# A change to a kernel

A Trainium2 kernel in Tile for eight cores. Each change is traced through the code before it is run; then its result is given, and at the end why.

## The inputs

From the reference program:

~~~python
kernel_name = 'mk_xattn_seq_d2_seqx_r8_557a71'
~~~

The reference program's inputs, by name, type and shape, before any split over the cores:

~~~text
x: bfloat16 [2, 512, 160]
ctx_2048: bfloat16 [2, 154, 256]
fside_S_0: bfloat16 [512]
L0_xattn_W_q: bfloat16 [160, 160]
L0_xattn_W_k: bfloat16 [256, 160]
L0_xattn_W_v: bfloat16 [256, 160]
L0_xattn_W_k_ip: bfloat16 [256, 160]
L0_xattn_W_v_ip: bfloat16 [256, 160]
L0_xattn_W_out: bfloat16 [160, 160]
L0_xattn_b_out: bfloat16 [160]
L1_xattn_a1_wq: bfloat16 [160, 1280]
L1_xattn_a1_wk: bfloat16 [160, 1280]
L1_xattn_a1_wv: bfloat16 [160, 1280]
L1_xattn_a1_wo: bfloat16 [1280, 160]
L1_xattn_a1_bo: bfloat16 [160]
L1_xattn_a2_wq: bfloat16 [160, 1280]
L1_xattn_a2_wk: bfloat16 [256, 1280]
L1_xattn_a2_wv: bfloat16 [256, 1280]
L1_xattn_a2_wo: bfloat16 [1280, 160]
L1_xattn_a2_bo: bfloat16 [160]
L1_xattn_ff_w1: bfloat16 [160, 1280]
L1_xattn_ff_b1: bfloat16 [1280]
L1_xattn_ff_w2: bfloat16 [640, 160]
L1_xattn_ff_b2: bfloat16 [160]
L1_xattn_ln1_g: bfloat16 [160]
L1_xattn_ln1_b: bfloat16 [160]
L1_xattn_ln2_g: bfloat16 [160]
L1_xattn_ln2_b: bfloat16 [160]
L1_xattn_ln3_g: bfloat16 [160]
L1_xattn_ln3_b: bfloat16 [160]
~~~

## The kernel

This version passes the check below. Parts that the changes do not touch are left out, as marked.

~~~python
import math
import concourse.bass as bass
from concourse import mybir
BF = mybir.dt.bfloat16
F32 = mybir.dt.float32
ACTF = mybir.ActivationFunctionType
ALU = mybir.AluOpType
AX = mybir.AxisListType
GROUPS = [list(range(8))]
SHIFT = 30.0
DEN_LIMIT = 1e28
WARM0 = 2
WARM1 = 1
HEAT0 = (0, 0, 3)
HEAT2 = 1
HEAT = (1, 2, 3, 1, 2, 3)
def input_shard_spec():
    grp = ("core_b", "hbm")
    return {
        "x": ("core_a", grp, None),
        "ctx_2048": ("core_a", None, None),
        "fside_S_0": (grp,),
        "L1_xattn_a1_wq": (None, grp),
        "L1_xattn_a1_wk": (None, grp),
        "L1_xattn_a1_wv": (None, grp),
        "L1_xattn_a1_wo": (grp, None),
    }
class Kernel:
    def __init__(self, tc, ins, outs, pool, psum):
        self.tc, self.nc, self.ins, self.out = tc, tc.nc, ins, outs[0]
        self.pool, self.psum = pool, psum
        self.run_pool = None
        self.t = {}
    def sb(self, name, shape, dtype=BF):
        t = (self.run_pool or self.pool).tile(list(shape), dtype, name=name)
        self.t[name] = t
        return t
    def big(self, dtype=F32):
        n = 1024 if dtype == F32 else 2048
        return self.psum.tile([128, n], dtype, name="big", tag="big", bufs=2)
    def sm(self, dtype=F32):
        n = 512 if dtype == F32 else 1024
        return self.psum.tile([128, n], dtype, name="sm", tag="sm", bufs=2)
    def pre(self, dtype=F32):
        n = 512 if dtype == F32 else 1024
        return self.psum.tile([128, n], dtype, name="pre", tag="pre", bufs=1)
    def warm(self, n, src):
        ps = self.pre()
        for _ in range(n):
            self.nc.tensor.matmul(ps[:], self.t["fill"][:, 0:128], src, start=True, stop=True)
    def acc(self):
        return self.psum.tile([128, 512], F32, name="acc", tag="acc", bufs=1)
    def acopy(self, out, in_):
        self.nc.scalar.copy(out, in_)
    def vcopy(self, out, in_):
        self.nc.vector.tensor_copy(out=out, in_=in_)
    def gcopy(self, out, in_):
        self.nc.gpsimd.tensor_copy(out=out, in_=in_)
    def rsqrt(self, out, in_, scale, half_ln, eps=None):
        kw = {} if eps is None else dict(bias=eps)
        self.nc.scalar.activation(out=out, in_=in_, func=ACTF.Ln, scale=scale, **kw)
        self.nc.scalar.activation(out=out, in_=out, func=ACTF.Exp, scale=-0.5, bias=half_ln)
    def load(self):
        nc, sb = self.nc, self.sb
        I = lambda n: self.ins[n]
        L0 = lambda n: self.ins["L0_xattn_" + n]
        L1 = lambda n: self.ins["L1_xattn_" + n]
        k80 = lambda ap: ap.rearrange("(p k) n -> p k n", p=80)
        e128 = lambda ap: ap.rearrange("(p k) n -> p k n", p=128)
        k128 = lambda ap: ap.rearrange("(k p) n -> p k n", p=128)
        def ld(eng, name, shape, src):
            t = sb(name, shape)
            eng.dma_start(out=t[:], in_=src)
        sp, act, g = nc.sync, nc.scalar, nc.gpsimd
        ld(sp, "x", [128, 160], I("x")[0])
        ld(act, "ctx", [77, 2, 256], I("ctx_2048")[0].rearrange("(k p) e -> p k e", p=77))
        ld(sp, "W_q", [80, 2, 160], k80(L0("W_q")[:, :]))
        ld(act, "W_k", [128, 2, 160], e128(L0("W_k")[:, :]))
        ld(sp, "W_k_ip", [128, 2, 160], e128(L0("W_k_ip")[:, :]))
        ld(sp, "W_v", [128, 2, 160], e128(L0("W_v")[:, :]))
        nc.scalar.preload_act_table_set("natural_log_exp_and_others")
        ld(sp, "W_v_ip", [128, 2, 160], e128(L0("W_v_ip")[:, :]))
        ld(sp, "W_out", [80, 2, 160], k80(L0("W_out")[:, :]))
        for nm in ("wq", "wk"):
            t = sb("a1_" + nm, [80, 2, 384])
            sp.dma_start(out=t[:, :, 0:320], in_=k80(L1("a1_" + nm)[:, :]))
        ld(sp, "a1_wv", [80, 2, 320], k80(L1("a1_wv")[:, :]))
        ld(sp, "a2_wk", [128, 2, 1280], e128(L1("a2_wk")[:, :]))
        ld(sp, "a2_wv", [128, 2, 1280], e128(L1("a2_wv")[:, :]))
        t = sb("a1_wo", [128, 3, 160])
        sp.dma_start(out=t[:, 0:2, :], in_=k128(L1("a1_wo")[0:256, :]))
        nc.vector.memset(t[64:128, 2, :], 0.0)
        sp.dma_start(out=t[0:64, 2, :], in_=L1("a1_wo")[256:320, :])
        ld(sp, "a2_wq", [80, 2, 1280], k80(L1("a2_wq")[:, :]))
        ld(sp, "a2_wo", [128, 10, 160], k128(L1("a2_wo")[:, :]))
        t = sb("ff_w1", [81, 2, 1280])
        sp.dma_start(out=t[0:80], in_=k80(L1("ff_w1")[:, :]))
        sp.dma_start(out=t[80:81, 1, :], in_=L1("ff_b1")[:].unsqueeze(0))
        ld(sp, "ff_w2", [128, 5, 160], L1("ff_w2")[:, :].rearrange("(p m) n -> p m n", p=128))
    def load_small(self, part):
        nc, sb, t, g = self.nc, self.sb, self.t, self.nc.gpsimd
        L1 = lambda n: self.ins["L1_xattn_" + n]
        row = lambda ap: ap[:].unsqueeze(0)
        if part == 0:
            mask = sb("mask", [128, 1])
            g.dma_start(out=mask[:], in_=self.ins["fside_S_0"][:].unsqueeze(1))
            brow = sb("brow", [1, 4, 160])
            g.dma_start(out=brow[:, 0, :], in_=row(self.ins["L0_xattn_b_out"]))
        names = ("ln1",) if part == 0 else ("ln2", "ln3")
        for nm in names:
            gain = sb(nm + "_g", [128, 160])
            g.dma_start(out=gain[:], in_=L1(nm + "_g")[:].unsqueeze(0).broadcast_to([128, 160]))
            shift = sb(nm + "_b", [1, 160])
            g.dma_start(out=shift[:], in_=row(L1(nm + "_b")))
        if part == 1:
            for k, nm in enumerate(("a1_bo", "a2_bo", "ff_b2")):
                g.dma_start(out=t["brow"][:, k + 1, :], in_=row(L1(nm)))
    def band(self, name, shape, width, base, pattern):
        g = self.nc.gpsimd
        t = self.sb(name, shape)
        g.memset(t[:], 1.0)
        neg = [[-a, n] for a, n in pattern]
        g.affine_select(out=t[:], in_=t[:], compare_op=ALU.is_ge, fill=0.0, base=base, pattern=pattern,
                        channel_multiplier=1)
        g.affine_select(out=t[:], in_=t[:], compare_op=ALU.is_ge, fill=0.0, base=width - 1 - base, pattern=neg,
                        channel_multiplier=-1)
        return t
    def consts(self):
        nc, sb, g, v = self.nc, self.sb, self.nc.gpsimd, self.nc.vector
        fill = sb("fill", [128, 512])
        v.memset(fill[:], 0.0)
        self.pe4 = nc.tensor.partition_id() & 4
        self.warm(WARM0, fill[:])
        ones = sb("ones", [128, 128])
        v.memset(ones[:], 1.0)
        t = sb("VXA", [128, 20, 13])
        v.memset(t[:, :, 8:9], 1.0)
        zoz = sb("zoz", [1, 384])
        v.memset(zoz[:], 0.0)
        v.memset(zoz[:, 128:256], 1.0)
        zrow = sb("zrow", [1, 320])
        v.memset(zrow[:], 0.0)
        self.eps = sb("eps", [128, 1], F32)
        v.memset(self.eps[:], 1e-5)
        self.half_ln = sb("half_ln", [128, 1], F32)
        v.memset(self.half_ln[:], 10 * math.log(2.0))
        self.shift = sb("shift", [128, 1], F32)
        v.memset(self.shift[:], -SHIFT)
        ident = sb("ident", [128, 128])
        g.memset(ident[:], 0.0)
        g.affine_select(out=ident[:], in_=ident[:], compare_op=ALU.not_equal, fill=1.0, base=0,
                        pattern=[[-1, 128]], channel_multiplier=1)
        hm = self.band("hm", [128, 16], 8, 0, [[-8, 16]])
        jm = sb("jm", [128, 4], F32)
        v.tensor_reduce(out=jm[:], in_=hm[:].rearrange("p (g j) -> p j g", j=4), axis=AX.X, op=ALU.add)
        qm4 = sb("qm4", [128, 1], F32)
        v.tensor_reduce(out=qm4[:], in_=hm[:, 0::5], axis=AX.X, op=ALU.add)
        self.dve4 = v.partition_id() & 4
        self.band("b32", [128, 4], 32, 0, [[-32, 4]])
        self.band("b22", [128, 4], 22, 0, [[-32, 4]])
        self.band("m80", [80, 20], 4, 0, [[-4, 20]])
        self.band("b26", [128, 4], 26, 0, [[-32, 4]])
    def casts(self):
        sb = self.sb
        self.maskf = sb("maskf", [128, 1], F32)
        self.gcopy(self.maskf[:], self.t["mask"][:])
    def consts_late(self):
        sb, g = self.sb, self.nc.gpsimd
        t = sb("V2A", [128, 20, 65])
        g.memset(t[:, :, 64:65], 1.0)
        t = sb("V2B", [128, 5, 4, 65])
        self.gcopy(t[:, :, :, 64:65], self.t["b26"][:].unsqueeze(1).unsqueeze(3).broadcast_to([128, 5, 4, 1]))
        sb("KT2", [128, 10, 160])
        t = sb("V1", [128, 4, 5, 65])
        g.memset(t[:, :, :, 64:65], 1.0)
        t = sb("halves", [128, 128])
        for h in range(2):
            self.gcopy(t[:, 64 * h:64 * h + 64].rearrange("p (a b) -> p a b", b=4),
                       self.t["ident"][:].rearrange("p (a h b) -> p h a b", h=2, b=4)[:, h])
        t = sb("a2a_in", [128, 8, 160])
        g.memset(t[:], 0.0)
        t = sb("O1", [128, 4, 6, 64])
        g.memset(t[:, :, 5, :], 0.0)
        t = sb("nT3", [81, 2, 128])
        g.memset(t[:], 1.0)
        for nm in ("a1_wq", "a1_wk"):
            self.gcopy(self.t[nm][:, :, 320:384], self.t[nm][:, :, 256:320])
        self.load_small(1)
    def consts_safe(self):
        sb, g = self.sb, self.nc.gpsimd
        hot = sb("hot", [128, 20])
        g.memset(hot[:], 0.0)
        g.affine_select(out=hot[:], in_=hot[:], compare_op=ALU.not_equal, fill=1.0, base=0, pattern=[[-1, 20]],
                        channel_multiplier=1)
        def fold(name, shape, src):
            o = sb(name, shape, F32)
            self.nc.vector.tensor_reduce(out=o[:], in_=src, axis=AX.X, op=ALU.add)
            return o
        def rows(name, shape, src, n):
            o = sb(name, shape)
            self.gcopy(o[:], src.unsqueeze(n).broadcast_to(shape))
        fold("blk4", [128, 4], hot[:].rearrange("p (a i) -> p i a", i=4))
        rows("sel4", [128, 5, 128], fold("grp4", [128, 5], hot[:].rearrange("p (a i) -> p a i", i=4))[:], 2)
        h8 = hot[:, 0:16].rearrange("p (a i j) -> p a j i", i=4, j=2)
        lo = fold("grp8", [128, 2, 2], h8)
        sel8 = sb("sel8", [128, 3, 2, 128])
        self.gcopy(sel8[:, 0:2], lo[:].unsqueeze(3).broadcast_to([128, 2, 2, 128]))
        hi = fold("grp2", [128, 2], hot[:, 16:20].rearrange("p (i j) -> p j i", j=2))
        self.gcopy(sel8[:, 2], hi[:].unsqueeze(2).broadcast_to([128, 2, 128]))
        b8 = sb("b8", [128, 4, 2], F32)
        h2 = hot[:].rearrange("p (a j) -> p a j", j=2)
        for i in range(4):
            self.nc.vector.tensor_reduce(out=b8[:, i, :], in_=h2[:, i::4, :].rearrange("p a j -> p j a"), axis=AX.X,
                                         op=ALU.add)
        fold("blk8", [128, 4], b8[:])
        selB = sb("selB", [128, 5, 4, 32])
        g.memset(selB[:], 0.0)
        g.affine_select(out=selB[:, 0:4], in_=selB[:, 0:4], compare_op=ALU.not_equal, fill=1.0, base=0,
                        pattern=[[-1, 4], [-4, 4], [0, 32]], channel_multiplier=1)
        g.affine_select(out=selB[:, 4], in_=selB[:, 4], compare_op=ALU.not_equal, fill=1.0, base=-16,
                        pattern=[[-1, 4], [0, 32]], channel_multiplier=1)
        selB2 = sb("selB2", [128, 5, 4, 32])
        g.memset(selB2[:], 0.0)
        g.affine_select(out=selB2[:], in_=selB2[:], compare_op=ALU.not_equal, fill=1.0, base=0,
                        pattern=[[-4, 5], [-1, 4], [0, 32]], channel_multiplier=1)
        mrow = sb("mrow", [128, 128])
        g.memset(mrow[:], 0.0)
    def prep0(self):
        nc, sb, t = self.nc, self.sb, self.t
        mm = nc.tensor.matmul
        ident = t["ident"]
        pt = self.sm(BF)
        for k in range(2):
            nc.tensor.transpose(pt[0:80, 128 * k:128 * k + 128], t["x"][:, k::2], ident[:])
        xT = sb("xT", [80, 2, 128])
        self.vcopy(xT[:].rearrange("p a b -> p (a b)"), pt[0:80, 0:256])
        ps = self.sm()
        for e in range(2):
            o = ps[:, 164 * e:164 * e + 164]
            c0 = t["ctx"][:, 0, e::2]
            c1 = t["ctx"][:, 1, e::2]
            mm(o[:, 4:81], c0, ident[0:77, 0:77], start=True, stop=True)
            mm(o[:, 81:154], c1, ident[0:77, 0:73], start=True, stop=True)
            mm(o[:, 0:4], c1, ident[0:77, 73:77], start=True, stop=True)
            mm(o[:, 154:164], c1, ident[0:77, 63:73], start=True, stop=True)
        cT = sb("ctxT", [128, 2, 164])
        self.acopy(cT[:].rearrange("p e c -> p (e c)"), ps[:, 0:328])
        sq = sb("sq", [128, 2, 4])
        psQ = self.big()
        for kc in range(2):
            mm(psQ[:, 0:128], t["W_q"][:, kc, 0:128], xT[:, kc, :], start=kc == 0, stop=kc == 1)
        self.idle(WARM1)
        KT = sb("KT", [128, 2, 164])
        psK = self.big()
        for o, w, a, b in ((0, "W_k", 4, 164), (160, "W_k_ip", 0, 4)):
            for kc in range(2):
                mm(psK[:, o:o + b - a], t[w][:, kc, 0:128], cT[:, kc, a:b], start=kc == 0, stop=kc == 1)
        self.acopy(KT[:, 0, :], psK[:, 0:164])
        QM = sb("QM", [128, 4, 128])
        QM4 = sb("QM4", [128, 128])
        QX = sb("QX", [32, 4, 128])
        bq = lambda ps, P, n: ps[0:P, 0:128].unsqueeze(1).broadcast_to([P, n, 128])
        bj = lambda P, n: t["jm"][0:P, 0:n].unsqueeze(2).broadcast_to([P, n, 128])
        nc.vector.tensor_tensor(out=QM[:], in0=bq(psQ, 128, 4), in1=bj(128, 4), op=ALU.mult)
        nc.vector.tensor_tensor(out=sq[:], in0=cT[:, :, 0:4], in1=cT[:, :, 0:4], op=ALU.mult)
        self.gram()
        def last_heads():
            ps4 = self.acc()
            for kc in range(2):
                for j in range(4):
                    mm(ps4[32 * j:32 * j + 32, 0:128], t["W_q"][:, kc, 128:160], xT[:, kc, :], start=kc == 0, stop=kc == 1)
            for o, w, a, b in ((128, "W_k", 4, 164), (288, "W_k_ip", 0, 4)):
                for kc in range(2):
                    for j in range(4):
                        mm(ps4[32 * j:32 * j + 32, o:o + b - a], t[w][:, kc, 128:160], cT[:, kc, a:b],
                           start=kc == 0, stop=kc == 1)
            self.vcopy(KT[:, 1, :], ps4[:, 128:292])
            nc.vector.tensor_scalar(out=QM4[:], in0=ps4[:, 0:128], scalar1=t["qm4"][:], scalar2=None, op0=ALU.mult)
            nc.vector.tensor_tensor(out=QX[:], in0=bq(ps4, 32, 4), in1=bj(32, 4), op=ALU.mult)
            for nm, c in (("KI", 0), ("KI4", 1)):
                o = sb(nm, [128, 4, 4])
                nc.gpsimd.tensor_tensor(out=o[:], in0=KT[:, c, 160:164].unsqueeze(1).broadcast_to([128, 4, 4]),
                                        in1=t["b32"][:].unsqueeze(2).broadcast_to([128, 4, 4]), op=ALU.mult)
        self.last_heads = last_heads
        self.rest = lambda: (self.gram_rest(), self.gram_evac())
    def persistent(self, f):
        run_pool, self.run_pool = self.run_pool, None
        f()
        self.run_pool = run_pool
    def gram(self):
        nc, sb, t = self.nc, self.sb, self.t
        mm = nc.tensor.matmul
        cT = t["ctxT"]
        self.psG = ps = self.pre()
        for kc in range(2):
            mm(ps[:, 0:164], cT[:, kc, 4:132], cT[:, kc, :], start=kc == 0, stop=kc == 1)
    def gram_rest(self):
        nc, t, ps = self.nc, self.t, self.psG
        mm, cT = nc.tensor.matmul, t["ctxT"]
        for kc in range(2):
            for j in range(4):
                mm(ps[32 * j:32 * j + 32, 164:328], cT[:, kc, 132:164], cT[:, kc, :], start=kc == 0, stop=kc == 1)
        for kc in range(2):
            mm(ps[:, 328:332], t["ones"][:], t["sq"][:, kc, :], start=kc == 0, stop=kc == 1)
    def gram_evac(self):
        nc, sb, t, ps = self.nc, self.sb, self.t, self.psG
        inv = sb("inv", [128, 4], F32)
        nc.vector.tensor_scalar(out=inv[:], in0=ps[:, 328:332], scalar1=1e-24, scalar2=None, op0=ALU.max)
        G = sb("G", [128, 2, 164])
        self.vcopy(G[:].rearrange("p a b -> p (a b)"), ps[:, 0:328])
        t["GA"] = G[:, 0, 4:164]
        GX = sb("GX", [128, 4, 128])
        nc.gpsimd.tensor_tensor(out=GX[:], in0=G[:, 1, 4:132].unsqueeze(1).broadcast_to([128, 4, 128]),
                                in1=t["b22"][:].unsqueeze(2).broadcast_to([128, 4, 128]), op=ALU.mult)
        GY = sb("GY", [128, 4, 32])
        nc.gpsimd.tensor_tensor(out=GY[:], in0=G[:, 1, 132:164].unsqueeze(1).broadcast_to([128, 4, 32]),
                                in1=t["b22"][:].unsqueeze(2).broadcast_to([128, 4, 32]), op=ALU.mult)
    def values0(self):
        nc, sb, t = self.nc, self.sb, self.t
        mm = nc.tensor.matmul
        cT = t["ctxT"]
        ps = self.pre()
        for kc in range(2):
            mm(ps[:, 0:160], cT[:, kc, 4:132], t["W_v"][:, kc, :], start=kc == 0, stop=kc == 1)
        for kc in range(2):
            for j in range(4):
                mm(ps[32 * j:32 * j + 32, 160:320], cT[:, kc, 132:164], t["W_v"][:, kc, :], start=kc == 0, stop=kc == 1)
        for k in range(2):
            for kc in range(2):
                mm(ps[0:80, 320 + 4 * k:324 + 4 * k], t["W_v_ip"][:, kc, k::2], cT[:, kc, 0:4],
                   start=kc == 0, stop=kc == 1)
        return ps
    def values0_evac(self, ps):
        nc, sb, t, g = self.nc, self.sb, self.t, self.nc.gpsimd
        inv, G = t["inv"], t["G"]
        VXA = t["VXA"]
        vb = sb("vb", [128, 168])
        self.vcopy(vb[:, 0:160], ps[:, 160:320])
        self.vcopy(vb[0:80, 160:168], ps[0:80, 320:328])
        self.vcopy(VXA[:, :, 0:8], ps[:, 0:160].rearrange("p (h d) -> p h d", d=8))
    def values0_late(self):
        nc, sb, t, g = self.nc, self.sb, self.t, self.nc.gpsimd
        inv, G, VXA, vb = t["inv"], t["G"], t["VXA"], t["vb"]
        VXB = sb("VXB", [128, 4, 4, 13])
        VX4 = sb("VX4", [128, 4, 13])
        tipB = sb("tipB", [128, 4])
        nc.vector.tensor_tensor(out=tipB[:], in0=G[:, 1, 0:4], in1=inv[:], op=ALU.mult)
        nc.vector.tensor_tensor(out=VXA[:, :, 9:13], in0=G[:, 0, 0:4].unsqueeze(1).broadcast_to([128, 20, 4]),
                                in1=inv[:].unsqueeze(1).broadcast_to([128, 20, 4]), op=ALU.mult)
        b22 = t["b22"]
        bm = lambda n: b22[:].unsqueeze(2).unsqueeze(3).broadcast_to([128, 4, 4, n])
        b4 = lambda n: b22[:].unsqueeze(2).broadcast_to([128, 4, n])
        v = vb[:, 0:160].rearrange("p (g j d) -> p g j d", j=4, d=8)
        self.gcopy(VXB[:, :, :, 8:9], bm(1))
        self.gcopy(VX4[:, :, 8:9], b4(1))
        g.tensor_tensor(out=VX4[:, :, 0:8], in0=v[:, 4], in1=b4(8), op=ALU.mult)
        g.tensor_tensor(out=VXB[:, :, :, 0:8], in0=v[:, 0:4], in1=bm(8), op=ALU.mult)
        g.tensor_tensor(out=VX4[:, :, 9:13], in0=tipB[:].unsqueeze(1).broadcast_to([128, 4, 4]), in1=b4(4), op=ALU.mult)
        for j in range(4):
            self.gcopy(VXB[:, :, j, 9:13], VX4[:, :, 9:13])
        vd = sb("vd", [80, 2, 20, 4])
        for k in range(2):
            g.tensor_tensor(out=vd[:, k], in0=vb[0:80, 160 + 4 * k:164 + 4 * k].unsqueeze(1).broadcast_to([80, 20, 4]),
                            in1=t["m80"][:].unsqueeze(2).broadcast_to([80, 20, 4]), op=ALU.mult)
    def ip_out(self):
        nc, sb, t = self.nc, self.sb, self.t
        ps = self.pre()
        for k in range(2):
            nc.tensor.matmul(ps[0:80, 0:160], t["vd"][:, k].rearrange("p h n -> p (h n)"), t["W_out"][:, k, :],
                             start=k == 0, stop=k == 1)
        VW = sb("VW", [80, 160])
        self.late = lambda: self.vcopy(VW[:], ps[0:80, 0:160])
    def prep2(self):
        nc, t = self.nc, self.t
        mm = nc.tensor.matmul
        cT = t["ctxT"]
        KT2 = t["KT2"]
        for q in range(4):
            ps = self.bg_tile()
            pr = range(3 * q, min(10, 3 * q + 3))
            for n, p in enumerate(pr):
                for kc in range(2):
                    mm(ps[:, 160 * n:160 * n + 160], t["a2_wk"][:, kc, 128 * p:128 * p + 128], cT[:, kc, 0:160],
                       start=kc == 0, stop=kc == 1)
            yield
            self.bg_copy(KT2[:, 3 * q:3 * q + len(pr), :].rearrange("p a b -> p (a b)"), ps[:, 0:160 * len(pr)])
            yield
        for c0, n in ((0, 512), (512, 512), (1024, 256)):
            ps = self.bg_tile()
            for kc in range(2):
                mm(ps[:, 0:n], cT[:, kc, 0:128], t["a2_wv"][:, kc, c0:c0 + n], start=kc == 0, stop=kc == 1)
            yield
            self.bg_copy(t["V2A"][:, c0 // 64:(c0 + n) // 64, 0:64], ps[:, 0:n].rearrange("p (h d) -> p h d", d=64))
            yield
            ps = self.bg_tile()
            for kc in range(2):
                for j in range(4):
                    mm(ps[32 * j:32 * j + 32, 0:n], cT[:, kc, 128:160], t["a2_wv"][:, kc, c0:c0 + n],
                       start=kc == 0, stop=kc == 1)
            yield
            i0, ni = c0 // 256, n // 256
            nc.vector.tensor_tensor(out=t["V2B"][:, i0:i0 + ni, :, 0:64],
                                    in0=ps[:, 0:n].rearrange("p (i k d) -> p i k d", k=4, d=64),
                                    in1=t["b26"][:].unsqueeze(1).unsqueeze(3).broadcast_to([128, ni, 4, 64]), op=ALU.mult)
            yield
    def bg(self, n, copy=None, tile=None):
        if self.fast:
            self.bg_copy = copy or self.vcopy
            self.bg_tile = tile or self.pre
            for _ in range(n):
                next(self.background, None)
    def heat(self, n, ps):
        if self.fast:
            for _ in range(n):
                self.nc.tensor.matmul(ps[:, 0:512], self.t["fill"][:, 0:128], self.t["fill"][:], start=True, stop=True)
    def idle(self, n, src=None):
        if self.fast:
            self.warm(n, self.t["fill"][:] if src is None else src)
    def max_to_rows(self):
        ps = self.sm(BF)
        self.nc.tensor.transpose(ps[:, 0:128], self.t["mrow"][:], self.t["ident"][:])
        mT = self.run_pool.tile([128, 128], BF, name="mT", tag="mT", bufs=1)
        self.vcopy(mT[:], ps[:, 0:128])
        return mT
    def max_blocks(self, mT, mask):
        o = self.run_pool.tile([128, 512], BF, name="mblk", tag="mblk", bufs=1)
        self.nc.vector.tensor_tensor(out=o[:].rearrange("p (i r) -> p i r", i=4),
                                     in0=mT[:].unsqueeze(1).broadcast_to([128, 4, 128]),
                                     in1=self.t[mask][:].unsqueeze(2).broadcast_to([128, 4, 128]), op=ALU.mult)
        return o
    def layer_norm_T(self, ps, k, out, heat=0, fill=None):
        nc, sb = self.nc, self.sb
        st = sb(f"st{k}", [128, 6], F32)
        nc.vector.bn_stats(out=st[:], in_=ps)
        mv = sb(f"mv{k}", [128, 2], F32)
        nc.vector.bn_aggr(out=mv[:], in_=st[:])
        rs = sb(f"rs{k}", [128, 1], F32)
        self.rsqrt(rs[:], mv[:, 1:2], 1.0, 0.0, eps=self.eps[:])
        xc = sb(f"xc{k}", [128, 160], F32)
        nc.vector.scalar_tensor_tensor(out=xc[:], in0=ps, scalar=mv[:, 0:1], in1=self.t[f"ln{k + 1}_g"][:],
                                       op0=ALU.subtract, op1=ALU.mult)
        self.split_hi(ps, k)
        if fill and k == 0:
            fill()
        xh = sb(f"xh{k}", [128, 160])
        nc.vector.tensor_scalar(out=xh[:], in0=xc[:], scalar1=rs[:], scalar2=None, op0=ALU.mult)
        if fill and k == 2:
            fill()
        if k < 2:
            self.res = self.split_lo(ps, k)
        if k == 2:
            pt = self.sm()
            o = [pt[0:80, 0:128], pt[0:80, 128:256]]
            for kc in range(2):
                nc.tensor.matmul(pt[0:80, 0:256], self.t["ln3_b"][:, kc::2], self.t["zoz"][:, 128 - 128 * kc:384 - 128 * kc],
                                 start=kc == 0, stop=False)
        else:
            o = [self.sm()[0:80, 0:128] for _ in range(2)]
            for kc in range(2):
                nc.tensor.matmul(o[kc], self.t[f"ln{k + 1}_b"][:, kc::2], self.t["ones"][0:1, :], start=True, stop=False)
        if k == 1:
            self.bg(1, tile=self.pre)
            self.bg(1, self.acopy)
            self.bg(1, tile=self.big)
        self.heat(heat, self.big() if k else self.pre())
        for kc in range(2):
            nc.tensor.matmul(o[kc], xh[:, kc::2], self.t["halves" if k == 2 else "ident"][:], start=False, stop=kc == 1 or k < 2)
        if k == 2:
            self.vcopy(out[0:80].rearrange("p a b -> p (a b)"), pt[0:80, 0:256])
        else:
            self.vcopy(out[0:80, 0, :], o[0])
            self.acopy(out[0:80, 1, :], o[1])
            if k == 1:
                self.bg(1)
    def split_hi(self, ps, k):
        self.acopy(self.sb(f"hi{k}", [128, 160])[:], ps)
    def split_lo(self, ps, k):
        hi = self.t[f"hi{k}"]
        lo = self.sb(f"lo{k}", [128, 160])
        self.nc.vector.tensor_tensor(out=lo[:], in0=ps, in1=hi[:], op=ALU.subtract)
        return hi, lo
    def open_residual(self, res, bias, rows="ident"):
        mm = self.nc.tensor.matmul
        o = self.acc()[:, 0:160]
        for n, r in enumerate(res):
            mm(o, self.t[rows][:], r[:], start=n == 0, stop=False)
        mm(o, self.t["ones"][0:1, :], self.t["brow"][:, bias, :], start=False, stop=False)
        return o
    def head_sums(self, o, n, A, B, B4, ra, rb, rb4):
        mm = self.nc.tensor.matmul
        ov = o[:, 0:20 * n].rearrange("p (g j d) -> p g j d", j=4, d=n)
        for h in range(20):
            mm(ov[:, h // 4, h % 4, :], A[:, h, :], ra[:, h, :], start=h == 0, stop=False)
        for j in range(4):
            mm(ov[:, 0:4, j, :], B[:, j, :], rb[:, 0:4, j, :], start=False, stop=False)
        mm(ov[:, 4, :, :], B4[:], rb4[:], start=False, stop=True)
    def layer0(self, safe):
        nc, sb, t = self.nc, self.sb, self.t
        mm = nc.tensor.matmul
        scale = 8 ** -0.5
        flat = lambda a: a.rearrange("p a b -> p (a b)")
        def kt(h, a, b):
            if h < 16:
                return t["KT"][32 * (h // 4):32 * (h // 4) + 32, 0, a:b]
            return t["KT"][32 * (h - 16):32 * (h - 16) + 32, 1, a:b]
        def qm(h):
            r = slice(32 * (h // 4), 32 * (h // 4) + 32)
            return t["QM"][r, h % 4, :] if h < 16 else t["QM4"][32 * (h - 16):32 * (h - 16) + 32, :]
        if safe:
            for j in range(5):
                hs = range(j, 16, 4) if j < 4 else range(16, 20)
                qb = (self.big(), self.big())
                for g, h in enumerate(hs):
                    mm(qb[g // 2][:, 512 * (g % 2):512 * (g % 2) + 150], qm(h), kt(h, 0, 150), start=True, stop=True)
                for k in range(2):
                    o = t["mrow"][:, j + 8 * k:j + 8 * k + 5:4] if j < 4 else t["mrow"][:, 16 + 2 * k:18 + 2 * k]
                    nc.vector.tensor_reduce(out=o, in_=qb[k][:].rearrange("p (g c) -> p g c", g=2)[:, :, 0:150],
                                            axis=AX.X, op=ALU.max, negate=True)
            mT = self.max_to_rows()
            mB = self.max_blocks(mT, "blk4")
        EA = sb("EA", [128, 20, 128])
        EB = sb("EB", [128, 4, 128])
        EB4 = sb("EB4", [128, 128])
        ekw = dict(func=ACTF.Exp, scale=scale)
        def scores_a(o, g):
            r = slice(32 * g, 32 * g + 32) if g < 4 else slice(0, 32)
            mm(o, t["KT"][r, g // 4, 0:128], flat(t["QM"][r] if g < 4 else t["QX"][:]), start=True, stop=not safe)
            if safe:
                mm(o, t["sel4"][:, g, :], mB[:], start=False, stop=True)
        def scores_b(o, hs, sel):
            for g, h in enumerate(hs):
                mm(o[32 * g:32 * g + 32, :], kt(h, 128, 160), qm(h), start=True, stop=not safe)
            if safe:
                mm(o, t["selB"][:, sel].rearrange("p a b -> p (a b)"), mT[:], start=False, stop=True)
        SA = [self.big(), self.big()]
        for g in range(4):
            scores_a(SA[g // 2][:, 512 * (g % 2):512 * (g % 2) + 512], g)
            if g == 1 and not safe:
                self.persistent(self.rest)
        nc.scalar.activation(out=flat(EA[:, 0:8, :]), in_=SA[0][:], **ekw)
        SB = self.sm()
        self.heat(HEAT0[0], SB)
        for j in range(4):
            scores_b(SB[:, 128 * j:128 * j + 128], range(j, 16, 4), j)
        nc.scalar.activation(out=flat(EB[:]), in_=SB[:, 0:512], **ekw)
        nc.scalar.activation(out=flat(EA[:, 8:16, :]), in_=SA[1][:], **ekw)
        if not safe:
            self.rsqrt(t["inv"][:], t["inv"][:], 2.0 ** 20, self.half_ln[:])
            self.persistent(self.last_heads)
            psV = self.values0()
            self.persistent(lambda: self.values0_evac(psV))
        GA = t["GA"]
        U0 = self.big()
        def gram_a(o, k):
            mm(o, GA[:, 0:128], flat(EA[:, 4 * k:4 * k + 4, :]), start=True, stop=False)
        def gram_b(o, k):
            mm(o, t["GX"][:, k, :], flat(EB[:]), start=False, stop=True)
        for k in range(2):
            gram_a(U0[:, 512 * k:512 * k + 512], k)
        for k in range(2):
            gram_b(U0[:, 512 * k:512 * k + 512], k)
        S4 = self.sm()
        scores_a(S4[:], 4)
        nc.scalar.activation(out=flat(EA[:, 16:20, :]), in_=S4[:], **ekw)
        S4B = self.acc()
        scores_b(S4B[:, 0:128], range(16, 20), 4)
        nc.scalar.activation(out=EB4[:], in_=S4B[:, 0:128], **ekw)
        WA = sb("WA", [128, 20, 128])
        WB = sb("WB", [128, 4, 128])
        WB4 = sb("WB4", [128, 128])
        nc.vector.tensor_tensor(out=flat(WA[:, 0:8, :]), in0=U0[:], in1=flat(EA[:, 0:8, :]), op=ALU.mult)
        if not safe:
            self.persistent(self.values0_late)
        U2, U3 = self.big()[:, 0:512], self.pre()[:]
        for k, u in ((2, U2), (3, U3)):
            gram_a(u, k)
            gram_b(u, k)
        UX = sb("UX", [128, 512])
        self.acopy(UX[:], U3)
        nc.vector.tensor_tensor(out=flat(WA[:, 8:12, :]), in0=U2, in1=flat(EA[:, 8:12, :]), op=ALU.mult)
        nc.vector.tensor_tensor(out=flat(WA[:, 12:16, :]), in0=UX[:], in1=flat(EA[:, 12:16, :]), op=ALU.mult)
        ps = self.sm()
        ea = flat(EA[:, 16:20, :])
        mm(ps[:], GA[:, 0:128], ea, start=True, stop=False)
        for j in range(4):
            mm(ps[:, 128 * j:128 * j + 128], t["GX"][:, j, :], EB4[:], start=False, stop=j == 3)
        U4 = sb("U4", [128, 512])
        self.acopy(U4[:], ps[:])
        nc.vector.tensor_tensor(out=flat(WA[:, 16:20, :]), in0=U4[:], in1=ea, op=ALU.mult)
        psB, psB4 = self.sm(), self.pre()
        gy = flat(t["GY"][:])
        mm(psB[:], gy, flat(EB[:]), start=True, stop=False)
        mm(psB4[:, 0:128], gy, EB4[:], start=True, stop=False)
        for g in range(4):
            mm(psB[32 * g:32 * g + 32, :], GA[:, 128:160], flat(EA[:, 4 * g:4 * g + 4, :]), start=False, stop=True)
        for j in range(4):
            mm(psB4[32 * j:32 * j + 32, 0:128], GA[:, 128:160], EA[:, 16 + j, :], start=False, stop=True)
        psR = self.sm()
        self.head_sums(psR, 13, EA, EB, EB4, t["VXA"], t["VXB"], t["VX4"])
        UB = sb("UB", [128, 512])
        self.acopy(UB[:], psB[:])
        nc.vector.tensor_tensor(out=WB4[:], in0=psB4[:, 0:128], in1=EB4[:], op=ALU.mult)
        nc.vector.tensor_tensor(out=flat(WB[:]), in0=UB[:], in1=flat(EB[:]), op=ALU.mult)
        R = sb("R", [128, 20, 13], F32)
        self.acopy(R[:].rearrange("p h d -> p (h d)"), psR[:, 0:260])
        ones = t["ones"][:, 0:20].unsqueeze(2)
        b22 = t["b22"][:].unsqueeze(2)
        psN = self.sm()
        self.heat(HEAT0[1], psN)
        self.head_sums(psN, 1, WA, WB, WB4, ones, b22.unsqueeze(2).broadcast_to([128, 4, 4, 1]), b22)
        for j in range(4):
            mm(S4B[:, 128:192].rearrange("p (g j n) -> p g j n", j=4, n=4)[:, :, j, :], t["QM"][:, j, :], t["KI"][:],
               start=True, stop=True)
        mm(S4B[:, 192:208], t["QM4"][:], flat(t["KI4"][:]), start=True, stop=True)
        ipsc = sb("ipsc", [128, 80], F32)
# ... lines 616 to 636 left out
        for kc in range(2):
            nc.tensor.transpose(pt[0:80, 128 * kc:128 * kc + 128], text[:, kc::2], t["ident"][:])
        tT = sb("tT", [80, 2, 128])
        self.acopy(tT[:].rearrange("p a b -> p (a b)"), pt[0:80, 0:256])
        if not safe:
            self.persistent(self.ip_out)
        self.heat(HEAT0[2], self.sm())
        for kc in range(2):
            mm(x1, tT[:, kc, :], t["W_out"][:, kc, :], start=False, stop=False)
        self.bg(1, tile=self.sm)
        self.heat(HEAT[0], self.big())
        sem = sb("sem", [128, 80], F32)
        nc.vector.tensor_tensor(out=v4(sem), in0=R[:, :, 9:13], in1=b4(rn), op=ALU.mult)
# ... lines 650 to 667 left out
        pt = self.sm(BF)
        nc.tensor.transpose(pt[0:80, 0:128], pp[:], t["ident"][:])
        pT = sb("pT", [80, 128])
        self.vcopy(pT[:], pt[0:80, 0:128])
        mm(x1, pT[:], t["VW"][:], start=False, stop=True)
        return x1
    def attn1(self, safe, x1):
        nc, sb, t, tc = self.nc, self.sb, self.t, self.tc
        mm = nc.tensor.matmul
        nT = sb("nT1", [80, 2, 128])
        self.layer_norm_T(x1, 0, nT, HEAT[1], lambda: (
# ... lines 679 to 690 left out
        KT = sb("KT1", [128, 3, 512])
        QT = sb("QT1", [128, 3, 512])
        V1 = t["V1"]
        def project_q(p, cp, ps=None, a=0, b=4):
            ps = ps or self.sm()
            e = every[:, bass.ds(self.pe4 + a, b - a), :]
            for kc in range(2):
                mm(ps[:, 0:128 * (b - a)].rearrange("p (s r) -> p s r", s=b - a), t["a1_wq"][:, kc, 128 * p:128 * p + 128],
                   e[:, :, 128 * kc:128 * kc + 128], start=kc == 0, stop=kc == 1)
            cp(QT[:, p, 128 * a:128 * b], ps[:, 0:128 * (b - a)])
        def project_k(p, a=0, b=4, cp=self.vcopy):
            ps = self.sm()
            e = every[:, bass.ds(self.pe4 + a, b - a), :]
            for kc in range(2):
                mm(ps[:, 0:128 * (b - a)].rearrange("p (s r) -> p s r", s=b - a), t["a1_wk"][:, kc, 128 * p:128 * p + 128],
                   e[:, :, 128 * kc:128 * kc + 128], start=kc == 0, stop=kc == 1)
            cp(KT[:, p, 128 * a:128 * b], ps[:, 0:128 * (b - a)])
        def project(p):
            project_q(p, self.vcopy)
            project_k(p)
        def values(c):
            ps = self.acc() if c % 2 else self.pre()
            e1 = every[:, bass.ds(self.pe4 + c, 1), :].rearrange("p a f -> p (a f)")
            for kc in range(2):
                mm(ps[:, 0:320], e1[:, 128 * kc:128 * kc + 128], t["a1_wv"][:, kc, :], start=kc == 0, stop=kc == 1)
            self.vcopy(V1[:, c, :, 0:64], ps[:, 0:320].rearrange("p (h d) -> p h d", d=64))
# ... lines 717 to 728 left out
        def sub_max(o, h, r0=0, n=4):
            if safe:
                mm(o, t["sel4"][:, h, :], mB[:, 128 * r0:128 * r0 + 128 * n], start=False, stop=True)
# ... lines 732 to 736 left out
        def scores(p, c):
            ps = self.big()
            for j in range(2):
                r = slice(64 * j, 64 * j + 64)
                mm(ps[:, 512 * j:512 * j + 512], KT[r, p, 128 * c:128 * c + 128], QT[r, p, :],
                   start=True, stop=not safe)
                sub_max(ps[:, 512 * j:512 * j + 512], 2 * p + j)
            nc.scalar.activation(out=E1[:, p, c].rearrange("p j r -> p (j r)"), in_=ps[:], **ekw)
        def scores_last(rh):
            ps = self.big()
            for c in range(4):
                r = slice(64 * (c % 2), 64 * (c % 2) + 64)
                o = ps[:, 512 * (c % 2) + 256 * (c // 2):512 * (c % 2) + 256 * (c // 2) + 256]
                mm(o, KT[r, 2, 128 * c:128 * c + 128], QT[r, 2, 256 * rh:256 * rh + 256], start=True, stop=not safe)
                sub_max(o, 4, 2 * rh, 2)
            nc.scalar.activation(out=E4[:, rh].rearrange("p a b r -> p (a b r)"), in_=ps[:], **ekw)
        def pv(h, e, r0, n, ps=None):
            ps = ps or self.sm()
            for rt in range(n):
                for c in range(4):
                    mm(ps[:, 65 * rt:65 * rt + 65], e(c, r0 + rt), V1[:, c, h, :], start=c == 0, stop=c == 3)
            o = ps[:, 0:65 * n].rearrange("p (r d) -> p r d", d=65)
            rc = self.recs[:, 20 + 4 * h + r0:20 + 4 * h + r0 + n]
            nc.vector.reciprocal(out=rc, in_=o[:, :, 64])
            return lambda: nc.vector.tensor_tensor(out=O1[:, r0:r0 + n, h, :], in0=o[:, :, 0:64],
                                                   in1=rc.unsqueeze(2).broadcast_to([128, n, 64]), op=ALU.mult)
        def flip(p, r0, n, cp, pt=None):
            pt = pt or self.sm(BF)
            for rt in range(n):
                nc.tensor.transpose(pt[:, 128 * rt:128 * rt + 128],
                                    O1[:, r0 + rt, 2 * p:2 * p + 2, :].rearrange("p h d -> p (h d)"), t["ident"][:])
            cp(O1T[:, p, 128 * r0:128 * r0 + 128 * n], pt[:, 0:128 * n])
        def out_proj(ps, q, p):
            for k in range(2):
                rt = 2 * q + k
                mm(ps[:, 160 * k:160 * k + 160], O1T[:, p, 128 * rt:128 * rt + 128], t["a1_wo"][:, p, :],
                   start=k == 0 and p == 0, stop=k == 1 and p == 2)
# ... lines 774 to 807 left out
        W = [self.acc(), self.big()[:, 0:512]]
# ... lines 809 to 821 left out
        with tc.collective(replica_groups=GROUPS, shared_outs=[a2a_out[:]], sems=1) as cc:
# ... lines 823 to 827 left out
            self.bg(2, tile=self.sm)
            self.idle(HEAT[3])
            cc.wait_inc(recv, inc, acquire=[a2a_out[:]])
        for s in range(4):
# ... lines 832 to 834 left out
    def attn2(self, safe, x2):
        nc, sb, t = self.nc, self.sb, self.t
        mm = nc.tensor.matmul
        nT = sb("nT2", [80, 2, 128])
        self.layer_norm_T(x2, 1, nT, HEAT[4])
        x3 = self.open_residual(self.res, 2)
        QT = sb("QT2", [128, 10, 128])
        KT, V2A, V2B = t["KT2"], t["V2A"], t["V2B"]
        def queries(q):
            ps = self.sm() if q % 2 or not q else self.pre()
            for n in range(2):
                p = 2 * q + n
                for kc in range(2):
                    mm(ps[:, 128 * n:128 * n + 128], t["a2_wq"][:, kc, 128 * p:128 * p + 128], nT[:, kc, :],
                       start=kc == 0, stop=kc == 1)
            (self.vcopy if q % 2 or q == 4 else self.acopy)(QT[:, 2 * q:2 * q + 2, :].rearrange("p a b -> p (a b)"), ps[:, 0:256])
# ... lines 851 to 863 left out
        EA = sb("EA2", [128, 2, 10, 128])
        EB = sb("EB2", [128, 5, 128])
        ekw = dict(func=ACTF.Exp, scale=0.125, **({} if safe else dict(bias=self.shift[:])))
        def scores_a(p0, n):
            ps = self.big()
            for p in range(p0, p0 + n):
                for j in range(2):
                    r = slice(64 * j, 64 * j + 64)
                    o = ps[:, 512 * j + 128 * (p - p0):512 * j + 128 * (p - p0) + 128]
                    mm(o, KT[r, p, 0:128], QT[r, p, :], start=not safe or p % 4 == 0, stop=not safe)
            if safe:
                for j in range(2):
                    mm(ps[:, 512 * j:512 * j + 128 * n], t["sel8"][:, p0 // 4, j, :], mB[:, 0:128 * n], start=False, stop=True)
            nc.scalar.activation(out=EA[:, :, p0:p0 + n, :].rearrange("p j i r -> p j (i r)"),
                                 in_=ps[:].rearrange("p (a b) -> p a b", a=2)[:, :, 0:128 * n], **ekw)
        def scores_b(b0, nb):
            ps = self.sm()
            for i in range(b0, b0 + nb):
                o = ps[:, 128 * (i - b0):128 * (i - b0) + 128]
                for k in range(4):
                    r = slice(64 * (k % 2), 64 * (k % 2) + 64)
                    mm(o[32 * k:32 * k + 32, :], KT[r, 2 * i + k // 2, 128:160], QT[r, 2 * i + k // 2, :],
                       start=True, stop=not safe)
                if safe:
                    mm(o, t["selB2"][:, i].rearrange("p a b -> p (a b)"), mT[:], start=False, stop=True)
            nc.scalar.activation(out=EB[:, b0:b0 + nb, :].rearrange("p i r -> p (i r)"), in_=ps[:, 0:128 * nb], **ekw)
# ... lines 890 to 903 left out
        def pv(i, ps):
            mm(ps[:, 0:260], EB[:, i, :], V2B[:, i].rearrange("p a b -> p (a b)"), start=True, stop=False)
            for k in range(4):
                h = 4 * i + k
                mm(ps[:, 65 * k:65 * k + 65], EA[:, h % 2, h // 2, :], V2A[:, h, :], start=False, stop=k == 3)
            o = ps[:, 0:260].rearrange("p (r d) -> p r d", d=65)
            rc = self.recs[:, 40 + 4 * i:44 + 4 * i]
            nc.vector.reciprocal(out=rc, in_=o[:, :, 64])
            nc.vector.tensor_tensor(out=O2[:, 4 * i:4 * i + 4, :], in0=o[:, :, 0:64],
                                    in1=rc.unsqueeze(2).broadcast_to([128, 4, 64]), op=ALU.mult)
        def flip(i0, n, tile, cp):
            for q in range(2 * n):
                nc.tensor.transpose(tile[:, 128 * q:128 * q + 128], O2f(i0 + q // 2, q % 2), t["ident"][:])
            cp(O2T[:, 2 * i0:2 * i0 + 2 * n, :].rearrange("p a b -> p (a b)"), tile[:, 0:256 * n])
        def out_proj(i0, n):
            for q in range(2 * i0, 2 * i0 + 2 * n):
                mm(x3, O2T[:, q, :], t["a2_wo"][:, q, :], start=False, stop=q == 9)
# ... lines 921 to 927 left out
        pv(2, self.sm())
        self.heat(HEAT2, self.sm())
        pv(3, self.big())
        flip(0, 2, self.pre(BF), self.acopy)
# ... lines 932 to 944 left out
    def ffn(self, x3, safe):
        nc, sb, t, tc = self.nc, self.sb, self.t, self.tc
        mm = nc.tensor.matmul
        nT = t["nT3"]
        self.layer_norm_T(x3, 2, nT, HEAT[5], None if safe else self.find_bad)
        def compute(arrived=None):
            h = []
            for m0, n in ((0, 2), (2, 2), (4, 1)):
                for part in (1, 0):
                    ps = (self.sm if m0 < 4 else self.pre)() if part else (self.big if m0 < 4 else self.sm)()
                    for m in range(m0, m0 + n):
                        for kc in range(2):
                            K = 80 + kc
# ... lines 958 to 986 left out
    def recs_good(self):
        nc, sb = self.nc, self.sb
        cl = sb("cl", [128, 80], F32)
        nc.vector.tensor_scalar(out=cl[:], in0=self.recs[:], scalar1=DEN_LIMIT, scalar2=1 / DEN_LIMIT,
                                op0=ALU.min, op1=ALU.max)
        good = sb("good", [128, 80])
        nc.vector.tensor_tensor(out=good[:], in0=cl[:], in1=self.recs[:], op=ALU.is_equal)
    def count_good(self):
        self.psC = self.pre()
        self.nc.tensor.matmul(self.psC[:, 0:80], self.t["ones"][:], self.t["good"][:], start=True, stop=True)
    def find_bad(self):
        nc, sb = self.nc, self.sb
        low = sb("low", [128, 1], F32)
        nc.vector.tensor_reduce(out=low[:], in_=self.psC[:, 0:80], axis=AX.X, op=ALU.min)
        bad = sb("bad", [128, 2])
        nc.vector.tensor_scalar(out=bad[:], in0=low[:].broadcast_to([128, 2]), scalar1=127.5, scalar2=None,
                                op0=ALU.is_lt)
# ... lines 1004 to 1011 left out
            def arrived():
                cc.wait_inc(recv, inc, acquire=[bads[:]])
                nc.vector.tensor_reduce(out=self.flag[:], in_=bads[:].rearrange("p a b -> p (a b)"), axis=AX.X,
                                        op=ALU.max)
            x4 = compute(arrived)
        return x4
    def run(self, safe):
        x1 = self.layer0(safe)
        x2 = self.attn1(safe, x1)
        x3 = self.attn2(safe, x2)
        self.ffn(x3, safe)
def kernel(tc, ins, outs):
    nc = tc.nc
    with tc.sbuf_pool(name="sbuf", bufs=1) as pool, tc.psum_pool(name="ps", bufs=1) as psum:
        k = Kernel(tc, ins, outs, pool, psum)
        k.recs = pool.tile([128, 80], F32, name="recs")
# ... lines 1028 to 1043 left out
~~~

## The check

Each version is built for the chip and then run in the instruction-level simulator with its race detector on. The run must end, and the outputs must be finite and agree with the reference within bounds. A version can fail by a data race, a semaphore race, a deadlock, NaN or inf, wrong values, a read of memory that it has not written, or a refusal by the build. The simulator fills memory that was never written with NaN and refuses most reads of bytes that still belong to an earlier tile. Tile gives a tile its slot at its first write; tiles of one tag take their slots in the order in which the code first writes them, while other ready work may be reordered; a deadlock over slots is found when the kernel is built. The race detector takes semaphore waits and drains, with what follows from them, as order. Queue order serves between TensorE's matmuls and transposes, except in the row-tile case below; on another engine it does not order a compute instruction's write after an earlier compute instruction's read, whatever the distance. It also counts as data races, when nothing orders them, two engines on one PSUM bank and 32-partition quadrant, reads included; two matmuls from different row tiles of one tiling mode into one bank and quadrant; and two Pool instructions in which different Q7 cores both read or both write the same 16 partitions, the cores being counted from each operand's start partition. A wait on an engine's compute instruction covers its earlier compute instructions. Most reads of SBUF or PSUM bytes last written under another tensor's name are refused, padding included.

## Change 1, to the kernel above

~~~diff
--- before.py
+++ after.py
@@ -264,6 +264,7 @@
         nc.vector.tensor_tensor(out=QM[:], in0=bq(psQ, 128, 4), in1=bj(128, 4), op=ALU.mult)
         nc.vector.tensor_tensor(out=sq[:], in0=cT[:, :, 0:4], in1=cT[:, :, 0:4], op=ALU.mult)
         self.gram()
+        self.heat(1, self.sm(), 256)
         def last_heads():
             ps4 = self.acc()
             for kc in range(2):
@@ -409,10 +410,10 @@
             self.bg_tile = tile or self.pre
             for _ in range(n):
                 next(self.background, None)
-    def heat(self, n, ps):
+    def heat(self, n, ps, width=512):
         if self.fast:
             for _ in range(n):
-                self.nc.tensor.matmul(ps[:, 0:512], self.t["fill"][:, 0:128], self.t["fill"][:], start=True, stop=True)
+                self.nc.tensor.matmul(ps[:, 0:width], self.t["fill"][:, 0:128], self.t["fill"][:, 0:width], start=True, stop=True)
     def idle(self, n, src=None):
         if self.fast:
             self.warm(n, self.t["fill"][:] if src is None else src)
~~~

### Trace

1. The diff, hunk by hunk.
   - In `prep0`, after `self.gram()`, it adds `self.heat(1, self.sm(), 256)`. This takes one more tile of PSUM tag "sm" (bufs=2, one 2 KiB bank each) and, if `self.fast` is true, issues one matmul into columns 0:256.
   - `heat` gains `width=512`. The output becomes `ps[:, 0:width]` and the moving operand `t["fill"][:, 0:width]`.

2. Existing callers of `heat`: `self.heat(heat, self.big() if k else self.pre())`, `self.heat(HEAT0[0], SB)`, `self.heat(HEAT2, self.sm())` and others pass two arguments. With width 512, `fill` is [128, 512], so `fill[:, 0:512]` equals `fill[:]`. Those calls are unchanged.

3. Operands of the new matmul. The stationary operand is `fill[:, 0:128]`, [128,128] bf16; the moving one is `fill[:, 0:256]`, bf16; the output is [128,256] fp32, 1024 bytes in one 2 KiB bank. `sm()` gives n = 512 in F32. The contraction is 128 on both sides. `fill` is written by `v.memset(fill[:], 0.0)` in `consts`. Is that before `prep0`? The calling order is in left-out kernel lines, but `prep0` already reads `ident` and `jm`, both made in `consts` after `fill`, and it calls `self.idle(WARM1)`, which reads `fill` when fast. The first two need `consts` to precede it.

4. `self.fast` must exist at that point. `idle` in the same `prep0` tests `if self.fast:` earlier, so the attribute is set, whichever value it has. If it is false, the body issues nothing and the tile from `self.sm()` is never written; a tile receives its slot at its first write, so it would take none.

5. Slots of tag "sm", in code order through `prep0`: `pt` (transposes of x, read by `vcopy` into xT), `ps` (ctx transposes, read by `acopy` into cT), then the new tile H. With two slots, H takes `pt`'s slot once `vcopy` to xT is done. Could this wait on something later? The reader of `pt` comes before the psQ matmuls, which read xT, and those precede H on the TensorE queue. No cycle there.

6. The next "sm" tile is `SB` in `layer0` (fast) or the mrow transpose (safe). It takes the slot of `ps`, freed by `acopy` to cT. The one after, `S4`, takes H's slot. H has no reader; its only accessor is its own matmul, so its release depends on that matmul alone. The existing `self.heat(HEAT0[2], self.sm())` has the same shape of never-read tile, and the release rule covers it: a release depends on all accessors. Rotation parity moves by one, but each tile's allocation waits for a free slot of its tag.

7. Does the parity shift create a slot deadlock later? Look for places where two "sm" tiles stay live while a third is wanted. From `S4`: `S4` is read by the Exp. `ps` (gram with EB4) is read by `acopy` to U4. `psB` is read by `acopy(UB)`, after `psR` is first written by `head_sums`; so psB and psR are live together, holding both slots, with `ps` and `S4` released by earlier readers. `psN` then needs psB's slot; `acopy(UB[:], psB[:])` precedes it in the code. None of these depends on which physical slot a tile has; H is simply finished by then. Slots rotate or come from a free pool, and two live tiles fit either way.

8. PSUM state. H's matmul has `start=True`, clearing written-bits of its whole bank over the four quadrants. Could an open accumulation group live in that bank? A bank of an "sm" slot belongs to one tile at a time, and `pt` held transposes that are already read. Other groups at this moment: `psG` in "pre" (columns 0:164, closed with stop), and psQ, psK in "big". They are in other banks: bufs 2×2 big banks + 2 sm + 1 pre + 1 acc = 8 banks. No overlap.

9. Does `gram_rest` rely on written-bits of the "pre" bank? Its groups start with `start=kc == 0` at new columns; H does not touch that bank.

10. Bank race between engines: the new TensorE write to `pt`'s bank against the VectorE read `vcopy(xT..., pt[0:80, 0:256])`. The slot's release depends on that read, so the matmul waits; moreover psQ's matmuls read xT, made by the same copy, and come before H in code order. Against the later S4 matmuls: same engine, full 128-row tiles? `scores_a` uses 32-row slices `t["KT"][r, ...]`, row tile 0 for `QX` in g=4, and S4 follows H in its bank. H is 128 rows, the later one 32 rows, so could they count as different row tiles overlapping? The race concerns row tiles of one tiling mode; a full-array matmul uses all row groups, and so does not run in another row tile beside these. The same succession, `self.heat(HEAT0[0], SB)` then 32-row `scores_b`, is only inactive as HEAT0[0] is 0, so it proves nothing. Here the tile release stands between.

11. Unread bytes: columns 256:512 of H are never written. Does anyone read them? H has no name binding after the call. S4 is written over all 512 columns by `scores_a(S4[:], 4)` before its Exp reads. In the parity swap `SB` is filled by four `scores_b` of 128 columns over all partitions. `psR` is read at 0:260, written 20·13 = 260. No stale read arises.

12. Values: zeros times zeros go to a discarded tile; nothing downstream changes. SBUF use is unchanged.

13. Weighing: no certain fault was found. The riskiest new access is H's write into the bank of `pt`; the line that closes it is `self.vcopy(xT[:]...)`, whose result psQ's earlier matmuls consume. The unseen kernel lines could matter for `fast`, which `idle` already reads. The forecast is that the version passes.

Verdict before the run: it passes the check (chance of passing: 95 in 100).

### Result

The version passed the check.

## Why change 1 passed

A near version deadlocked:

~~~text
concourse.bass_interp.DeadlockException: Deadlock detected!
Tile pre_244 (needed by I-245, InstMatmult from kernel.py::50) is waiting for a slot of tag 'pre' (without tag= or offset=, a tile's tag is its name) of pool 'ps' (bufs=1); all of that tag's slots are held by pre_241.
If the tiles on a line above must be live at the same time, raise bufs= for their tag or give some of them another tag.
Core 0, ins I-251, InstMatmult from kernel.py::528 deadlocked waiting for instruction I-245, InstMatmult from kernel.py::50 to start in instruction I-251
[cut]
~~~

From that version to this one:

~~~diff
--- before.py
+++ after.py
@@ -48,5 +48,5 @@
         ps = self.pre()
         for _ in range(n):
-            self.nc.tensor.matmul(ps[:, 0:src.shape[-1]], self.t["fill"][:, 0:128], src, start=True, stop=True)
+            self.nc.tensor.matmul(ps[:], self.t["fill"][:, 0:128], src, start=True, stop=True)
     def acc(self):
         return self.psum.tile([128, 512], F32, name="acc", tag="acc", bufs=1)
@@ -265,5 +265,5 @@
         nc.vector.tensor_tensor(out=sq[:], in0=cT[:, :, 0:4], in1=cT[:, :, 0:4], op=ALU.mult)
         self.gram()
-        self.idle(1, t["fill"][:, 0:256])
+        self.heat(1, self.sm(), 256)
         def last_heads():
             ps4 = self.acc()
@@ -411,8 +411,8 @@
             for _ in range(n):
                 next(self.background, None)
-    def heat(self, n, ps):
+    def heat(self, n, ps, width=512):
         if self.fast:
             for _ in range(n):
-                self.nc.tensor.matmul(ps[:, 0:512], self.t["fill"][:, 0:128], self.t["fill"][:], start=True, stop=True)
+                self.nc.tensor.matmul(ps[:, 0:width], self.t["fill"][:, 0:128], self.t["fill"][:, 0:width], start=True, stop=True)
     def idle(self, n, src=None):
         if self.fast:
~~~

The added warm-up matmul needs a PSUM tile at a point where `gram` has just filled `self.psG = ps = self.pre()`. That tile stays live: `self.persistent(self.rest)` in `layer0` runs `gram_rest` and `gram_evac` only later, and tag "pre" has `bufs=1`. The line that keeps the version right is `self.heat(1, self.sm(), 256)`, which draws from tag "sm", `bufs=2`. Of the two earlier "sm" tiles, `pt` has its last reader in the copy to `xT` and `ps` in the copy to `cT`, both written before the new call, so the slot it needs comes free without any later instruction.

The near version wrote `self.idle(1, t["fill"][:, 0:256])`, and `warm` takes `self.pre()`. Its message says pre_244 waits for tag 'pre' (bufs=1), held by pre_241. That is `psG`: the new call follows `self.gram()` directly, tiles of one tag are first written in code order, and the tag has one slot. The second tile's first write thus waits for a release that depends on `gram_rest` and `gram_evac`, which come later in the code, while I-251, whose line number is that of the first `mm` in `scores_a`, waits behind I-245; the matmuls of `gram_rest` are coded after the first score matmuls.

The deciding rule, from the message and the stated slot rule: a tile's first write waits for a free slot of its tag, in code order, a slot is freed only after all accessors of its tile, and here, as the message shows, later matmuls wait behind the one that waits for its slot, so those accessors cannot run first. The narrower width in `heat` and the full-width `warm` do not decide it.

The trace in hindsight. Step 5 decided it: the new "sm" tile waits only for `pt`, whose reader precedes it, and step 6 adds that nothing reads it afterwards. Steps 8 and 9 note that `psG` holds the "pre" bank, without asking what a second "pre" tile there would have done; the near run answers that. The value of `self.fast` and the call order of `consts` and `prep0` rest on left-out lines, as steps 3, 4 and 13 partly say. The result settles the slot doubts of steps 5 to 7 and the bank doubt of step 10 for the simulator; the chip was not run.

To carry over. When an added matmul takes a scratch PSUM tile, check whether an earlier tile of the same tag is still awaiting accessors coded after the new write; with `bufs=1` that is a deadlock at build if those accessors wait behind the new write, and a tag whose earlier tiles already have their last readers avoids it.
